# A change to a kernel

A Trainium2 kernel in raw Bass. Each change is traced through the code before it is run; then its result is given, and at the end why.

## The inputs

From the reference program:

~~~python
kernel_name = 'mk_macaron_d1_jaxref_r8_6b26a0'
_drawn_inputs = setup_inputs
def setup_inputs(seed: int=0):
    np.random.seed(seed)
    _w = jnp.asarray
    def _L0_attn_setup():
        import jax, jax.numpy as jnp
        import numpy as np
        HEADS = 8
        BLOCK = 32
        key = jax.random.key(seed)
        ks = jax.random.split(key, 4)
        b, n, d, f = (4, 512, 128, 128)
        x = jax.random.normal(ks[0], (b, n, d), dtype=jnp.float32)
        w_qkv = jax.random.normal(ks[1], (3 * d, d), dtype=jnp.float32) * d ** (-0.5)
        w_out = jax.random.normal(ks[2], (d, d), dtype=jnp.float32) * d ** (-0.5)
        b_out = jnp.zeros((d,), dtype=jnp.float32)
        proj = jax.random.normal(ks[3], (HEADS, d // HEADS, f), dtype=jnp.float32) * (d // HEADS) ** (-0.5)
        return {'x': x, 'w_qkv': w_qkv, 'w_out': w_out, 'b_out': b_out, 'proj': proj}
    _L0_attn_in = _L0_attn_setup()
    def _L0_ffn_setup():
        import jax, jax.numpy as jnp
        import numpy as np
        HIDDEN = 128
        INTER = 512
        key = jax.random.key(seed)
        k1, k2, k3, k4, k5 = jax.random.split(key, 5)
        hidden_states = jax.random.normal(k1, (4, 256, HIDDEN), dtype=jnp.float32)
        W1 = jax.random.normal(k2, (HIDDEN, INTER), dtype=jnp.float32) * (1.0 / np.sqrt(HIDDEN))
        b1 = jax.random.normal(k3, (INTER,), dtype=jnp.float32) * 0.02
        W2 = jax.random.normal(k4, (INTER, HIDDEN), dtype=jnp.float32) * (1.0 / np.sqrt(INTER))
        b2 = jax.random.normal(k5, (HIDDEN,), dtype=jnp.float32) * 0.02
        return {'hidden_states': hidden_states, 'W1': W1, 'b1': b1, 'W2': W2, 'b2': b2}
    _L0_ffn_in = _L0_ffn_setup()
    _d = {'L0_attn_x': _L0_attn_in['x'], 'L0_attn_w_qkv': _L0_attn_in['w_qkv'], 'L0_attn_w_out': _L0_attn_in['w_out'], 'L0_attn_b_out': _L0_attn_in['b_out'], 'L0_attn_proj': _L0_attn_in['proj'], 'L0_ffn_W1': _L0_ffn_in['W1'], 'L0_ffn_b1': _L0_ffn_in['b1'], 'L0_ffn_W2': _L0_ffn_in['W2'], 'L0_ffn_b2': _L0_ffn_in['b2']}
    _x0 = _d['L0_attn_x']
    _d['L0_attn_x'] = jax.random.normal(jax.random.fold_in(jax.random.key(seed), 1), (4, 512, 128), dtype=_x0.dtype)
    del _x0
    return _d
def setup_inputs(seed=0):
    import zlib
    import numpy as np
    out = dict(_drawn_inputs(seed))
    spreads = {'L0_attn_b_out': (0.0, 0.1)}
    factors = {'L0_attn_proj': 4.806, 'L0_ffn_b1': 5.173, 'L0_ffn_b2': 3.11}
    for name, (base, spread) in spreads.items():
        noise = np.random.default_rng([zlib.crc32(name.encode()), seed]).standard_normal(out[name].shape)
        drawn = base * np.exp(spread * noise) if base else spread * noise
        out[name] = jnp.asarray(drawn.astype(out[name].dtype))
    for name, factor in factors.items():
        out[name] = (out[name] * factor).astype(out[name].dtype)
    return out
~~~

## The kernel

This version passes the check below. Parts that the changes do not touch are left out, as marked.

~~~python
from contextlib import ExitStack
import concourse.bass as bass
from concourse import mybir
F32 = mybir.dt.float32
F32R = mybir.dt.float32r
ALU = mybir.AluOpType
ACT = mybir.ActivationFunctionType
P = 128
D = 128
INTER = 512
NI = INTER // P
HEADS = 8
HD = D // HEADS
F = 128
BLOCK = 32
CHUNK = 512
NT = CHUNK // P
NB = P // BLOCK
VW = HD + 1
ROWS = 4 * HD
GROUP = 2
NG = HEADS // GROUP
# ... lines 23 to 25 left out
def macaron_kernel(nc, x, w_qkv, w_out, b_out, proj, W1, b1, W2, b2, out):
    B, N, _ = x.shape
    NC = B * N // CHUNK
    x_chunks = x.rearrange("b n d -> (b n) d").rearrange("(c t p) d -> c p t d", p=P, t=NT)
    out_chunks = out.rearrange("b n d -> (b n) d").rearrange("(c t p) d -> c p t d", p=P, t=NT)
    with ExitStack() as ctx:
        def sb(name, shape, dt=F32):
            return ctx.enter_context(nc.sbuf_tensor(name, shape, dt))
        def sem(name):
            return ctx.enter_context(nc.semaphore(name))
        w1 = sb("w1", [P, INTER])
        w1_hi = sb("w1_hi", [P, INTER], F32R)
        w1_lo = sb("w1_lo", [P, INTER], F32R)
        w2 = sb("w2", [P, NI, D])
# ... lines 40 to 44 left out
        wout_rows = sb("wout_rows", [P, D])
        woutT = sb("woutT", [P, D])
        proj_rows = sb("proj_rows", [ROWS, HEADS, F])
        proj_round = sb("proj_round", [ROWS, HEADS, F], F32R)
        proj_packed = sb("proj_packed", [ROWS + 1, HEADS, F], F32R)
        bias_rows = sb("bias_rows", [NI + 1, D])
        bias_cols = sb("bias_cols", [P, NI + 1])
        bout_bc = sb("bout_bc", [P, D])
# ... lines 53 to 62 stand in the diff
        gap_sq = [sb(f"gap_sq{k}", [P, NT]) for k in range(3)]
        both = [sb(f"both{k}", [P, NT, 2]) for k in range(3)]
        spread = [sb(f"spread{k}", [P, NT]) for k in range(3)]
        mean = [sb(f"mean{k}", [P, NT]) for k in range(3)]
        var_eps = [sb(f"var_eps{k}", [P, NT]) for k in range(3)]
        rstd = [sb(f"rstd{k}", [P, NT]) for k in range(3)]
        xn = [sb(f"xn{k}", [P, NT, D]) for k in range(3)]
        xnT_hi = [sb(f"xnT_hi{k}", [P, CHUNK], F32R) for k in range(3)]
        xnT_lo = [sb(f"xnT_lo{k}", [P, CHUNK], F32R) for k in range(3)]
        hidden = [sb(f"hidden{k}", [P, NI, CHUNK]) for k in range(2)]
        yT = [sb(f"yT{k}", [P, CHUNK]) for k in range(2)]
        qk_hi = sb("qk_hi", [P, 2, CHUNK], F32R)
        qk_lo = sb("qk_lo", [P, 2, CHUNK], F32R)
        qk_packed = sb("qk_packed", [ROWS + 1, 2, HEADS, CHUNK], F32R)
        expo = sb("expo", [P, 2, 2, CHUNK])
        feat = sb("feat", [P, FEAT_BUFS, 2, CHUNK])
        scores_sb = sb("scores_sb", [P, 2, GROUP, NT, BLOCK])
        v_blocks = sb("v_blocks", [P, NT, HEADS, NB, VW])
        z = sb("z", [P, 2, HEADS // 2, NB])
        z_inv = sb("z_inv", [P, 2, HEADS // 2, NB])
# ... lines 83 to 92 stand in the diff
        w_act = sem("w_act")
        consts = sem("consts")
        w_turned = sem("w_turned")
        w_split = sem("w_split")
        turned = [sem(f"turned{k}") for k in range(3)]
        hidden_sum = [sem(f"hidden_sum{k}") for k in range(2)]
        y_sum = [sem(f"y_sum{k}") for k in range(2)]
        y_turned = [sem(f"y_turned{k}") for k in range(2)]
# ... lines 101 to 108 left out
        scores_out = sem("scores_out")
        xn_hi = [sem(f"xn_hi{k}") for k in range(3)]
        hidden_ready = [sem(f"hidden_ready{k}") for k in range(2)]
        y_ready = [sem(f"y_ready{k}") for k in range(2)]
        qk_hi_ready = sem("qk_hi_ready")
        v_ready = sem("v_ready")
        attnT_ready = sem("attnT_ready")
        stat_part = [sem(f"stat_part{k}") for k in range(3)]
        xn_ready = [sem(f"xn_ready{k}") for k in range(3)]
        xn_lo = [sem(f"xn_lo{k}") for k in range(3)]
        feat_ready = sem("feat_ready")
        z_part = sem("z_part")
        attn_ready = sem("attn_ready")
        x1_ready = sem("x1_ready")
        x2_ready = sem("x2_ready")
        x3_ready = sem("x3_ready")
# ... lines 125 to 145 stand in the diff
                    for r in (0, 2 * HD):
                        sp.dma_start(qk_packed[r:r + HD, s, :, :].bitcast(F32),
                                     qk_hi[:, s, :].bitcast(F32)).then_inc(qk_moved, 16)
                wait(sp, qk_lo_ready, c + 1)
                for s in range(2):
                    for r in (HD, 3 * HD):
                        sp.dma_start(qk_packed[r:r + HD, s, :, :].bitcast(F32),
                                     qk_lo[:, s, :].bitcast(F32)).then_inc(qk_moved, 16)
# ... lines 154 to 169 stand in the diff
            sp.wait_ge(stored, 16 * NC)
        @block.tensor
        def _(pe):
            def turn_normed(k, c, bank):
                for t in range(NT):
                    wait(pe, xn_ready[k], NT * c + t + 1)
                    mm = pe.transpose(bank[:, t * P:(t + 1) * P], xn[k][:, t, :], ident[:, :])
                mm.then_inc(turned[k], 1)
            def split_product(bank, w_hi, w_lo, k, tokens=slice(0, CHUNK)):
# ... lines 179 to 193 stand in the diff
                    mm = pe.transpose(bank[:, t * P:(t + 1) * P], yT[k][:, t * P:(t + 1) * P], ident[:, :])
                mm.then_inc(y_turned[k], 1)
            def qk_product(c):
                wait(pe, xn_hi[1], c + 1)
                wait(pe, xn_lo[1], c + 1)
                for s in range(2):
                    mm = split_product(wide[0][:, s, :], wqk_hi[:, s, :], wqk_lo[:, s, :], 1)
                mm.then_inc(qk_sum, 1)
            def v_product(c):
                for t in range(NT):
                    bank, tokens = wide[1][:, 0, t * D:(t + 1) * D], slice(t * P, (t + 1) * P)
                    pe.matmul(bank, xnT_hi[1][:, tokens], wv_hi[:, :], start=True, stop=False)
                    pe.matmul(bank, xnT_hi[1][:, tokens], wv_lo[:, :], start=False, stop=False)
                    mm = pe.matmul(bank, xnT_lo[1][:, tokens], wv_hi[:, :], start=False, stop=True)
                mm.then_inc(v_sum, 1)
            def feature_product(c, h):
                for s in range(2):
                    mm = pe.matmul(wide[h % 2][:, s, :], proj_packed[:, h, :], qk_packed[:, s, h, :],
                                   start=True, stop=True)
                mm.then_inc(t_sum, 1)
# ... lines 214 to 224 stand in the diff
            def mix(c, g):
                wait(pe, scores_out, NG * c + g + 1)
                for hh in range(GROUP):
# ... lines 228 to 234 stand in the diff
                mm.then_inc(mixed, 1)
            def turn_attn(c, bank):
                wait(pe, attn_ready, 2 * c + 2)
                for j in range(NB):
                    mm = pe.transpose(bank[:, j * P:(j + 1) * P],
                                      attn[:, j, :, :].rearrange("p h d -> p (h d)"), ident[:, :])
                mm.then_inc(attn_turned, 1)
            def out_product(c, bank):
                wait(pe, attnT_ready, c + 1)
                for t in range(NT):
                    mm = pe.matmul(bank[:, t * D:(t + 1) * D],
# ... lines 246 to 371 stand in the diff
                wait(act, turned[k], c + 1)
                nc.scalar.copy(xnT_hi[k][:, :], bank).then_inc(xn_hi[k], 1)
            def relu(k, c, i, bank):
                wait(act, hidden_sum[k], NI * c + i + 1)
                nc.scalar.activation(hidden[k][:, i, :], bank, ACT.Relu,
                                     bias=bias_cols[:, i:i + 1]).then_inc(hidden_ready[k], 1)
            def y_out(k, c, bank):
                wait(act, y_sum[k], c + 1)
                nc.scalar.activation(yT[k][:, :], bank, ACT.Identity, bias=bias_cols[:, NI:NI + 1],
                                     scale=0.5).then_inc(y_ready[k], 1)
            def exp(c, h):
                wait(act, t_sum, HEADS * c + h + 1)
                wait(act, feat_ready, HEADS * c + h - 1)
                nc.scalar.activation(expo[:, h % 2, :, :], wide[h % 2][:, :, :], ACT.Exp,
                                     bias=minus_one[:, 0:1]).then_inc(exp_done, 1)
            def scores_copy(c, g):
# ... lines 388 to 394 stand in the diff
                nc.scalar.copy(qk_hi[:, :, :], wide[0][:, :, :]).then_inc(qk_hi_ready, 1)
            def v_copy(c):
                wait(act, v_sum, c + 1)
                wait(act, mixed, NG * c)
                for j in range(NB):
# ... lines 400 to 468 stand in the diff
                base = 4 * c
                for t in range(NT):
                    bn = nc.vector.bn_stats(stats[k][:, t, :], src[:, t, :])
                bn.then_inc(stat_part[k], 1)
                even, odd = stats[k][:, :, 0:3], stats[k][:, :, 3:6]
# ... lines 474 to 479 left out
                nc.vector.tensor_scalar(spread[k][:, :], both[k][:, :, 1], 1.0 / D, EPS, ALU.mult, ALU.add).then_inc(stat_part[k], 1)
# ... lines 481 to 483 left out
            def norm_apply(k, c, src):
                wait(dve, rstd_ready[k], c + 1)
                for t in range(NT):
                    nc.vector.tensor_scalar(xn[k][:, t, :], src[:, t, :], mean[k][:, t:t + 1],
                                            rstd[k][:, t:t + 1], ALU.subtract, ALU.mult).then_inc(xn_ready[k], 1)
            def normed_lo(k, c, bank):
                wait(dve, xn_hi[k], c + 1)
                nc.vector.tensor_tensor(xnT_lo[k][:, :], bank, xnT_hi[k][:, :].bitcast(F32),
                                        ALU.subtract).then_inc(xn_lo[k], 1)
            def feature(c, h):
                wait(dve, exp_done, HEADS * c + h + 1)
                wait(dve, scored, HEADS * c + h + 1 - FEAT_BUFS if h >= FEAT_BUFS else HEADS * c)
                nc.vector.scalar_tensor_tensor(
                    out=feat[:, h % FEAT_BUFS, :, :], in0=expo[:, h % 2, :, :], scalar=1.0,
# ... lines 498 to 504 stand in the diff
                wait(dve, z_part, 4 * c + 2 * half + 1)
                nc.vector.reciprocal(z_inv[:, half, :, :], z[:, half, :, :]).then_inc(z_part, 1)
                wait(dve, z_part, 4 * c + 2 * half + 2)
                wait(dve, attn_turned, c)
                nc.vector.tensor_tensor(
                    attn[:, :, n * half:n * (half + 1), :].rearrange("p j h d -> p h j d"),
# ... lines 511 to 577 stand in the diff
                nc.vector.tensor_copy(wqk_hi[:, s, :].rearrange("p (d h) -> p d h", h=HEADS),
                                      turned_w[:, s, :].rearrange("p (h d) -> p d h", h=HEADS)).then_inc(w_split, 1)
            nc.vector.tensor_copy(wv_hi[:, :], turned_w[:, 2, :]).then_inc(w_split, 1)
            dve.wait_ge(w_split, 5)
            for s in range(2):
                nc.vector.tensor_tensor(wqk_lo[:, s, :].rearrange("p (d h) -> p d h", h=HEADS),
                                        turned_w[:, s, :].rearrange("p (h d) -> p d h", h=HEADS),
                                        wqk_hi[:, s, :].rearrange("p (d h) -> p d h", h=HEADS).bitcast(F32),
                                        ALU.subtract).then_inc(w_split, 1)
            nc.vector.tensor_tensor(wv_lo[:, :], turned_w[:, 2, :], wv_hi[:, :].bitcast(F32),
                                    ALU.subtract).then_inc(w_split, 1)
            nc.vector.tensor_copy(woutT[:, :], turned_w[:, 3, :]).then_inc(w_split, 1)
            dve.wait_ge(w_loaded[W_PROJ], 16 * 4)
            nc.vector.tensor_copy(proj_round[:, :, :], proj_rows[:, :, :]).then_inc(w_split, 1)
            nc.vector.tensor_copy(proj_packed[0:2 * HD, :, :], proj_rows[0:2 * HD, :, :]).then_inc(w_split, 1)
# ... lines 593 to 613 stand in the diff
                wait(pool, stat_part[k], 4 * (c + 1))
                nc.gpsimd.tensor_tensor(rstd[k][:, :], var_eps[k][:, :], minus_half[:, :], ALU.pow).then_inc(rstd_ready[k], 1)
            def add_bout(c):
                wait(pool, x1_ready, c + 1)
                wait(pool, x2_ready, c)
# ... lines 619 to 631 stand in the diff
            pool.wait_ge(pool_set, 2)
# ... lines 633 to 648 stand in the diff
    import numpy as _np
    import concourse.bacc as _bacc
    from concourse import mybir as _mybir
    from concourse.bass_utils import run_bass_kernel_spmd as _run
    nc = _bacc.Bacc("TRN2", target_bir_lowering=False, num_devices=1)
# ... lines 654 to 663 left out
~~~

## The check

Each version is built for the chip and then run in the instruction-level simulator with its race detector on. The run must end, and the outputs must be finite and agree with the reference within bounds. A version can fail by a data race, a semaphore race, a deadlock, NaN or inf, wrong values, a read of memory that it has not written, or a refusal by the build. The simulator fills memory that was never written with NaN and refuses most reads of bytes that still belong to an earlier tile.

## Change 1, to the kernel above

~~~diff
--- before.py
+++ after.py
@@ -53,10 +53,11 @@
         ident = sb("ident", [P, P])
         minus_half = sb("minus_half", [P, NT])
         minus_one = sb("minus_one", [P, 1])
-        x_in = sb("x_in", [P, NT, D])
+        x_in = sb("x_in", [P, NC, NT, D])
         x1 = sb("x1", [P, NT, D])
         x1_bout = sb("x1_bout", [P, NT, D])
         x2 = sb("x2", [P, NT, D])
+        x2_kept = sb("x2_kept", [P, NT, D])
         x3 = sb("x3", [P, NT, D])
         stats = [sb(f"stats{k}", [P, NT, 6]) for k in range(3)]
         gap = [sb(f"gap{k}", [P, NT]) for k in range(3)]
@@ -83,10 +84,12 @@
         attn = sb("attn", [P, NB, HEADS, HD])
         attnT = sb("attnT", [P, NT, NB, BLOCK])
         wide = [ctx.enter_context(nc.psum_tensor(f"wide{i}", [P, 2, CHUNK], F32)) for i in range(2)]
-        S = [ctx.enter_context(nc.psum_tensor(f"S{i}", [P, CHUNK], F32))[:, :] for i in range(2)]
-        O = ctx.enter_context(nc.psum_tensor("O", [P, 2, CHUNK], F32))
+        S = ctx.enter_context(nc.psum_tensor("S", [P, CHUNK], F32))[:, :]
+        O = ctx.enter_context(nc.psum_tensor("O", [P, CHUNK], F32))[:, :]
+        X = [ctx.enter_context(nc.psum_tensor(f"X{i}", [P, CHUNK], F32))[:, :] for i in range(2)]
         w_loaded = [sem(f"w_loaded{i}") for i in range(7)]
-        x_loaded = sem("x_loaded")
+        x_first = sem("x_first")
+        x_rest = sem("x_rest")
         qk_moved = sem("qk_moved")
         stored = sem("stored")
         pool_set = sem("pool_set")
@@ -125,21 +128,19 @@
         qk_lo_ready = sem("qk_lo_ready")
         rstd_ready = [sem(f"rstd_ready{k}") for k in range(3)]
         x1_bout_ready = sem("x1_bout_ready")
+        x2_kept_ready = sem("x2_kept_ready")
         W_W1, W_QKV, W_BIAS, W_W2, W_PROJ, W_OUT, W_BOUT = range(7)
         def wait(eng, semaphore, count):
             if not isinstance(count, int) or count > 0:
                 eng.wait_ge(semaphore, count)
         block = ctx.enter_context(nc.Block())
         def schedule(eng, step):
-            step(0, True, None)
+            step(0, ffn_a=False, prepare=True, ffn_b=False)
             with eng.Fori(1, NC - 1) as c:
-                step(c, True, True)
-            step(NC - 1, None, True)
+                step(c, ffn_a=True, prepare=True, ffn_b=True)
+            step(NC - 1, ffn_a=False, prepare=False, ffn_b=True)
         @block.sync
         def _(sp):
-            def load_x(c):
-                wait(sp, x1_ready, c)
-                sp.dma_start(x_in[:, :, :], x_chunks[c]).then_inc(x_loaded, 16)
             def move_qk(c):
                 wait(sp, qk_hi_ready, c + 1)
                 for s in range(2):
@@ -154,16 +155,17 @@
             def store(c):
                 wait(sp, x3_ready, c + 1)
                 sp.dma_start(out_chunks[c], x3[:, :, :]).then_inc(stored, 16)
-            def step(c, ffn_a, ffn_b):
-                if ffn_a is not None:
-                    load_x(c + 1)
+            def step(c, ffn_a, prepare, ffn_b):
+                if prepare:
                     move_qk(c + 1)
-                if ffn_b is not None:
+                if ffn_b:
                     store(c - 1)
-            load_x(0)
+            sp.dma_start(x_in[:, 0, :, :], x_chunks[0]).then_inc(x_first, 16)
             sp.dma_start(w1[:, :], W1).then_inc(w_loaded[W_W1], 16)
             sp.dma_start(wqkv_rows[:, :, :], w_qkv.rearrange("(s r) d -> r s d", s=3)).then_inc(w_loaded[W_QKV], 16)
             sp.dma_start(w2[:, :, :], W2.rearrange("(i p) d -> p i d", p=P)).then_inc(w_loaded[W_W2], 16)
+            for c in range(1, NC):
+                sp.dma_start(x_in[:, c, :, :], x_chunks[c]).then_inc(x_rest, 16)
             move_qk(0)
             schedule(sp, step)
             store(NC - 1)
@@ -179,15 +181,14 @@
                 pe.matmul(bank, w_hi, xnT_hi[k][:, tokens], start=True, stop=False)
                 pe.matmul(bank, w_lo, xnT_hi[k][:, tokens], start=False, stop=False)
                 return pe.matmul(bank, w_hi, xnT_lo[k][:, tokens], start=False, stop=True)
-            def ffn_up(k, half, pair):
-                for i in range(2):
-                    cols = slice((2 * half + i) * P, (2 * half + i + 1) * P)
-                    split_product(pair[:, i, :], w1_hi[:, cols], w1_lo[:, cols], 2 * k).then_inc(hidden_sum[k], 1)
-            def ffn_down(k, c, bank):
-                for i in range(NI):
-                    wait(pe, hidden_ready[k], NI * c + i + 1)
-                    mm = pe.matmul(bank, w2[:, i, :], hidden[k][:, i, :], start=(i == 0), stop=(i == NI - 1))
-                mm.then_inc(y_sum[k], 1)
+            def ffn_up(k, i, bank):
+                cols = slice(i * P, (i + 1) * P)
+                split_product(bank, w1_hi[:, cols], w1_lo[:, cols], 2 * k).then_inc(hidden_sum[k], 1)
+            def ffn_down(k, c, i, bank):
+                wait(pe, hidden_ready[k], NI * c + i + 1)
+                mm = pe.matmul(bank, w2[:, i, :], hidden[k][:, i, :], start=(i == 0), stop=(i == NI - 1))
+                if i == NI - 1:
+                    mm.then_inc(y_sum[k], 1)
             def turn_y(k, c, bank):
                 wait(pe, y_ready[k], c + 1)
                 for t in range(NT):
@@ -214,11 +215,13 @@
             def score(c, h):
                 g = h // GROUP
                 wait(pe, feat_ready, HEADS * c + h + 1)
+                if h and h % GROUP == 0:
+                    wait(pe, scores_out, NG * c + h // GROUP)
                 for t in range(NT):
                     for j in range(NB):
                         tok = slice(t * P + j * BLOCK, t * P + (j + 1) * BLOCK)
                         col = ((h % GROUP) * NT + t) * BLOCK
-                        mm = pe.matmul(S[g % 2][j * BLOCK:(j + 1) * BLOCK, col:col + BLOCK],
+                        mm = pe.matmul(S[j * BLOCK:(j + 1) * BLOCK, col:col + BLOCK],
                                        feat[:, h % FEAT_BUFS, 1, tok], feat[:, h % FEAT_BUFS, 0, tok],
                                        start=True, stop=True)
                 mm.then_inc(scored, 1)
@@ -228,7 +231,7 @@
                     h = g * GROUP + hh
                     col = (h % (HEADS // 2)) * NB * VW
                     for t in range(NT):
-                        mm = pe.matmul(O[t * BLOCK:(t + 1) * BLOCK, h // (HEADS // 2), col:col + NB * VW],
+                        mm = pe.matmul(O[t * BLOCK:(t + 1) * BLOCK, col:col + NB * VW],
                                        scores_sb[:, g % 2, hh, t, :],
                                        v_blocks[:, t, h, :, :].rearrange("p j w -> p (j w)"),
                                        start=True, stop=True)
@@ -246,126 +249,130 @@
                                    attnT[:, t, :, :].rearrange("p j q -> p (j q)"), woutT[:, :],
                                    start=True, stop=True)
                 mm.then_inc(out_sum, 1)
-            def step(c, ffn_a, ffn_b):
-                O0, O1 = O[:, 0, :], O[:, 1, :]
+            def ffn_a_early(c):
+                wait(pe, xn_lo[0], c + 1)
+                for i in range(NI):
+                    if i >= 2:
+                        wait(pe, hidden_ready[0], NI * c + i - 1)
+                    ffn_up(0, i, X[i % 2])
+                wait(pe, hidden_ready[0], NI * c + 3)
+                for i in range(NI):
+                    ffn_down(0, c, i, X[0])
+                turn_y(0, c, X[1])
+            def step(c, ffn_a, prepare, ffn_b):
                 wait(pe, qk_moved, 8 * 16 * (c + 1))
-                wait(pe, qk_lo_ready, c + 1)
                 feature_product(c, 0)
+                if ffn_b:
+                    turn_normed(2, c - 1, X[0])
                 wait(pe, v_ready, NB * (c + 1))
                 feature_product(c, 1)
-                wait(pe, x2_ready, c)
+                if ffn_a:
+                    turn_normed(0, c + 1, X[1])
                 score(c, 0)
                 wait(pe, feat_ready, HEADS * c + 1)
                 feature_product(c, 2)
+                if ffn_a:
+                    wait(pe, xn_lo[2], c)
+                    wait(pe, xn_lo[0], c + 2)
+                    ffn_up(0, 0, X[0])
+                    ffn_up(0, 1, X[1])
                 score(c, 1)
-                if ffn_b is not None:
-                    turn_normed(2, c - 1, O1)
                 wait(pe, feat_ready, HEADS * c + 2)
                 feature_product(c, 3)
-                wait(pe, attnT_ready, c)
+                if ffn_a:
+                    wait(pe, hidden_ready[0], NI * (c + 1) + 1)
+                    ffn_up(0, 2, X[0])
+                    wait(pe, hidden_ready[0], NI * (c + 1) + 2)
+                    ffn_up(0, 3, X[1])
                 score(c, 2)
-                if ffn_a is not None:
-                    wait(pe, xn_lo[2], c)
-                    turn_normed(0, c + 1, O1)
+                wait(pe, x2_ready, c)
+                mix(c, 0)
                 wait(pe, feat_ready, HEADS * c + 3)
                 feature_product(c, 4)
+                if ffn_a:
+                    wait(pe, hidden_ready[0], NI * (c + 1) + 3)
+                    ffn_down(0, c + 1, 0, X[0])
+                    ffn_down(0, c + 1, 1, X[0])
                 score(c, 3)
-                if ffn_a is not None:
-                    wait(pe, xn_lo[0], c + 2)
-                    wait(pe, feat_ready, HEADS * c + 4)
-                    ffn_up(0, 0, wide[1])
-                mix(c, 0)
-                if ffn_a is not None:
-                    wait(pe, feat_ready, HEADS * c + 5)
-                    ffn_up(0, 1, wide[0])
-                    wait(pe, hidden_ready[0], NI * (c + 1) + 2)
-                else:
-                    wait(pe, feat_ready, HEADS * c + 4)
+                wait(pe, feat_ready, HEADS * c + 4)
                 feature_product(c, 5)
-                wait(pe, scores_out, NG * c + 1)
+                if ffn_a:
+                    ffn_down(0, c + 1, 2, X[0])
+                    ffn_down(0, c + 1, 3, X[0])
                 score(c, 4)
-                if ffn_a is not None:
-                    wait(pe, hidden_ready[0], NI * (c + 1) + 4)
-                else:
-                    wait(pe, feat_ready, HEADS * c + 5)
+                mix(c, 1)
+                wait(pe, feat_ready, HEADS * c + 5)
                 feature_product(c, 6)
+                if ffn_a:
+                    turn_y(0, c + 1, X[1])
                 score(c, 5)
-                if ffn_a is not None:
-                    ffn_down(0, c + 1, O1)
-                mix(c, 1)
+                if ffn_b:
+                    wait(pe, xn_lo[2], c)
+                    ffn_up(1, 0, X[0])
                 wait(pe, feat_ready, HEADS * c + 6)
                 feature_product(c, 7)
-                wait(pe, scores_out, NG * c + 2)
                 score(c, 6)
-                if ffn_a is not None:
-                    turn_y(0, c + 1, O1)
+                wait(pe, attn_ready, 2 * c + 1)
+                mix(c, 2)
+                if ffn_b:
+                    if ffn_a:
+                        wait(pe, x1_ready, c + 2)
+                    ffn_up(1, 1, X[1])
                 score(c, 7)
-                if ffn_a is not None:
-                    wait(pe, x1_ready, c + 2)
-                else:
-                    wait(pe, xn_lo[2], c)
-                mix(c, 2)
-                if ffn_b is not None:
-                    wait(pe, xn_lo[2], c)
+                if ffn_b:
+                    wait(pe, hidden_ready[1], NI * (c - 1) + 1)
+                    ffn_up(1, 2, X[0])
+                    wait(pe, hidden_ready[1], NI * (c - 1) + 2)
+                    ffn_up(1, 3, X[1])
+                mix(c, 3)
+                if prepare:
+                    if ffn_b:
+                        wait(pe, hidden_ready[1], NI * (c - 1) + 3)
+                    turn_normed(1, c + 1, X[0])
                     wait(pe, feat_ready, HEADS * c + 7)
-                    ffn_up(1, 0, wide[0])
+                    qk_product(c + 1)
+                if ffn_b:
+                    wait(pe, hidden_ready[1], NI * c)
+                turn_attn(c, X[1])
+                if prepare:
                     wait(pe, feat_ready, HEADS * c + 8)
-                    ffn_up(1, 1, wide[1])
-                mix(c, 3)
-                if ffn_a is not None:
-                    wait(pe, scores_out, NG * c + 3)
-                    turn_normed(1, c + 1, S[0])
-                    if ffn_b is not None:
-                        wait(pe, hidden_ready[1], NI * (c - 1) + 2)
-                    else:
-                        wait(pe, feat_ready, HEADS * c + 7)
-                    qk_product(c + 1)
-                wait(pe, scores_out, NG * c + 4)
-                turn_attn(c, S[1])
-                if ffn_b is not None:
-                    ffn_down(1, c - 1, O1)
-                out_product(c, O0)
-                if ffn_a is not None:
-                    if ffn_b is not None:
-                        wait(pe, hidden_ready[1], NI * c)
-                    else:
-                        wait(pe, feat_ready, HEADS * c + 8)
                     v_product(c + 1)
-                if ffn_b is not None:
-                    wait(pe, xn_lo[1], c + 2 if ffn_a is not None else c + 1)
-                    wait(pe, scores_out, NG * c + 3)
-                    turn_y(1, c - 1, S[0])
+                out_product(c, O)
+                if ffn_b:
+                    for i in range(NI):
+                        ffn_down(1, c - 1, i, X[0])
+                    turn_y(1, c - 1, X[1])
             pe.wait_ge(consts, 1)
-            turn_normed(0, 0, O[:, 1, :])
             pe.wait_ge(w_loaded[W_BIAS], 32)
-            pe.transpose(S[0][:, 0:NI + 1], bias_rows[:, :], ident[0:NI + 1, 0:NI + 1]).then_inc(w_turned, 1)
+            pe.transpose(S[:, 0:NI + 1], bias_rows[:, :], ident[0:NI + 1, 0:NI + 1]).then_inc(w_turned, 1)
+            turn_normed(0, 0, X[1])
             pe.wait_ge(w_loaded[W_QKV], 16)
             for s in range(3):
                 pe.transpose(wide[1][:, 0, s * D:(s + 1) * D], wqkv_rows[:, s, :], ident[:, :])
             pe.wait_ge(w_loaded[W_OUT], 16)
             pe.transpose(wide[1][:, 0, 3 * D:4 * D], wout_rows[:, :], ident[:, :]).then_inc(w_turned, 1)
             pe.wait_ge(w_split, 2)
-            pe.wait_ge(xn_lo[0], 1)
-            ffn_up(0, 0, wide[0])
+            pe.wait_ge(w_loaded[W_W2], 16)
+            ffn_a_early(0)
+            turn_normed(1, 0, X[0])
             pe.wait_ge(w_split, 9)
-            ffn_up(0, 1, wide[1])
-            pe.wait_ge(w_loaded[W_W2], 16)
-            ffn_down(0, 0, O[:, 1, :])
-            turn_y(0, 0, O[:, 0, :])
-            turn_normed(1, 0, S[0])
             qk_product(0)
             v_product(0)
-            pe.wait_ge(w_split, 14)
-            pe.wait_ge(consts, 6)
+            pe.wait_ge(x1_ready, 1)
+            turn_normed(0, 1, X[1])
+            ffn_a_early(1)
+            pe.wait_ge(w_split, 13)
+            pe.wait_ge(consts, 7)
             schedule(pe, step)
-            pe.wait_ge(y_ready[1], NC - 1)
-            turn_normed(2, NC - 1, O[:, 1, :])
+            turn_normed(2, NC - 1, X[0])
             pe.wait_ge(xn_lo[2], NC)
-            ffn_up(1, 0, wide[0])
-            ffn_up(1, 1, wide[1])
-            pe.wait_ge(x2_ready, NC)
-            ffn_down(1, NC - 1, O[:, 0, :])
-            turn_y(1, NC - 1, O[:, 1, :])
+            ffn_up(1, 0, wide[0][:, 0, :])
+            ffn_up(1, 1, wide[0][:, 1, :])
+            ffn_up(1, 2, wide[1][:, 0, :])
+            ffn_up(1, 3, wide[1][:, 1, :])
+            for i in range(NI):
+                ffn_down(1, NC - 1, i, X[0])
+            turn_y(1, NC - 1, O)
         @block.scalar
         def _(act):
             def normed_hi(k, c, bank):
@@ -388,7 +395,7 @@
                 wait(act, scored, HEADS * c + GROUP * (g + 1))
                 wait(act, mixed, NG * c + g - 1)
                 nc.scalar.copy(scores_sb[:, g % 2, :, :, :].rearrange("p h t q -> p (h t q)"),
-                               S[g % 2][:, 0:GROUP * NT * BLOCK]).then_inc(scores_out, 1)
+                               S[:, 0:GROUP * NT * BLOCK]).then_inc(scores_out, 1)
             def qk_copy(c):
                 wait(act, qk_sum, c + 1)
                 wait(act, qk_moved, 8 * 16 * c)
@@ -400,69 +407,78 @@
                     rows = slice(j * BLOCK, (j + 1) * BLOCK)
                     nc.scalar.copy(v_blocks[rows, :, :, j, 0:HD].rearrange("p t h d -> p (t h) d"),
                                    wide[1][rows, 0, :].rearrange("p (th d) -> p th d", d=HD)).then_inc(v_ready, 1)
-            def step(c, ffn_a, ffn_b):
-                exp(c, 0)
-                exp(c, 1)
-                exp(c, 2)
-                scores_copy(c, 0)
-                if ffn_b is not None:
-                    normed_hi(2, c - 1, O[:, 1, :])
-                exp(c, 3)
-                if ffn_a is not None:
-                    normed_hi(0, c + 1, O[:, 1, :])
-                exp(c, 4)
-                scores_copy(c, 1)
-                if ffn_a is not None:
-                    relu(0, c + 1, 0, wide[1][:, 0, :])
-                    relu(0, c + 1, 1, wide[1][:, 1, :])
-                    relu(0, c + 1, 2, wide[0][:, 0, :])
-                    relu(0, c + 1, 3, wide[0][:, 1, :])
-                exp(c, 5)
-                exp(c, 6)
-                scores_copy(c, 2)
-                if ffn_a is not None:
-                    y_out(0, c + 1, O[:, 1, :])
-                exp(c, 7)
-                scores_copy(c, 3)
-                if ffn_b is not None:
-                    relu(1, c - 1, 0, wide[0][:, 0, :])
-                    relu(1, c - 1, 1, wide[0][:, 1, :])
-                    relu(1, c - 1, 2, wide[1][:, 0, :])
-                    relu(1, c - 1, 3, wide[1][:, 1, :])
-                if ffn_a is not None:
-                    normed_hi(1, c + 1, S[0][:, :])
-                    qk_copy(c + 1)
+            def attn_copy(c):
                 wait(act, attn_turned, c + 1)
                 wait(act, out_sum, c)
                 nc.scalar.copy(attnT[:, :, :, :].rearrange("p t j q -> p j t q"),
-                               S[1][:, :].rearrange("p (j t q) -> p j t q", j=NB, t=NT)).then_inc(attnT_ready, 1)
-                if ffn_b is not None:
-                    y_out(1, c - 1, O[:, 1, :])
-                if ffn_a is not None:
+                               X[1].rearrange("p (j t q) -> p j t q", j=NB, t=NT)).then_inc(attnT_ready, 1)
+            def step(c, ffn_a, prepare, ffn_b):
+                exp(c, 0)
+                if ffn_b:
+                    normed_hi(2, c - 1, X[0])
+                exp(c, 1)
+                if ffn_a:
+                    normed_hi(0, c + 1, X[1])
+                exp(c, 2)
+                if ffn_a:
+                    relu(0, c + 1, 0, X[0])
+                    relu(0, c + 1, 1, X[1])
+                scores_copy(c, 0)
+                exp(c, 3)
+                if ffn_a:
+                    relu(0, c + 1, 2, X[0])
+                    relu(0, c + 1, 3, X[1])
+                exp(c, 4)
+                scores_copy(c, 1)
+                exp(c, 5)
+                if ffn_a:
+                    y_out(0, c + 1, X[0])
+                exp(c, 6)
+                scores_copy(c, 2)
+                if ffn_b:
+                    relu(1, c - 1, 0, X[0])
+                exp(c, 7)
+                if ffn_b:
+                    relu(1, c - 1, 1, X[1])
+                scores_copy(c, 3)
+                if ffn_b:
+                    relu(1, c - 1, 2, X[0])
+                    relu(1, c - 1, 3, X[1])
+                if prepare:
+                    normed_hi(1, c + 1, X[0])
+                    qk_copy(c + 1)
+                attn_copy(c)
+                if prepare:
                     v_copy(c + 1)
+                if ffn_b:
+                    y_out(1, c - 1, X[0])
             act.dma_start(bias_rows[0:NI, :], b1.rearrange("(i p) -> i p", p=P)).then_inc(w_loaded[W_BIAS], 16)
             act.dma_start(bias_rows[NI:NI + 1, :], b2.rearrange("(a d) -> a d", a=1)).then_inc(w_loaded[W_BIAS], 16)
             act.dma_start(wout_rows[:, :], w_out).then_inc(w_loaded[W_OUT], 16)
             for r in range(0, ROWS, HD):
                 act.dma_start(proj_rows[r:r + HD, :, :], proj.rearrange("h d f -> d h f")).then_inc(w_loaded[W_PROJ], 16)
             act.dma_start(bout_bc[:, :], b_out.rearrange("(a d) -> a d", a=1).broadcast_to([P, D])).then_inc(w_loaded[W_BOUT], 16)
-            normed_hi(0, 0, O[:, 1, :])
             act.wait_ge(w_turned, 1)
-            nc.scalar.copy(bias_cols[:, 0:NI], S[0][:, 0:NI])
-            nc.scalar.mul(bias_cols[:, NI:NI + 1], S[0][:, NI:NI + 1], 0.5).then_inc(w_act, 1)
+            nc.scalar.copy(bias_cols[:, 0:NI], S[:, 0:NI])
+            nc.scalar.mul(bias_cols[:, NI:NI + 1], S[:, NI:NI + 1], 0.5).then_inc(w_act, 1)
+            normed_hi(0, 0, X[1])
             act.wait_ge(w_act, 1)
             for i in range(NI):
-                relu(0, 0, i, wide[i // 2][:, i % 2, :])
-            y_out(0, 0, O[:, 1, :])
-            normed_hi(1, 0, S[0][:, :])
+                relu(0, 0, i, X[i % 2])
+            y_out(0, 0, X[0])
+            normed_hi(1, 0, X[0])
             qk_copy(0)
-            act.wait_ge(consts, 6)
+            act.wait_ge(consts, 7)
             v_copy(0)
+            normed_hi(0, 1, X[1])
+            for i in range(NI):
+                relu(0, 1, i, X[i % 2])
+            y_out(0, 1, X[0])
             schedule(act, step)
-            normed_hi(2, NC - 1, O[:, 1, :])
+            normed_hi(2, NC - 1, X[0])
             for i in range(NI):
                 relu(1, NC - 1, i, wide[i // 2][:, i % 2, :])
-            y_out(1, NC - 1, O[:, 0, :])
+            y_out(1, NC - 1, X[0])
         @block.vector
         def _(dve):
             def norm_stats(k, c, src):
@@ -498,7 +514,7 @@
                     in1=wide[h % 2][:, :, :], op0=ALU.min, op1=ALU.max).then_inc(feat_ready, 1)
             def divide(c, half):
                 n = HEADS // 2
-                sums = O[:, half, 0:n * NB * VW].rearrange("p (h j w) -> p h j w", h=n, j=NB)
+                sums = O[:, 0:n * NB * VW].rearrange("p (h j w) -> p h j w", h=n, j=NB)
                 wait(dve, mixed, NG * c + 2 * (half + 1))
                 nc.vector.tensor_scalar(z[:, half, :, :], sums[:, :, :, HD], Z_EPS, None,
                                         ALU.add).then_inc(z_part, 1)
@@ -511,67 +527,66 @@
                     sums[:, :, :, 0:HD],
                     z_inv[:, half, :, :].rearrange("p h (j a) -> p h j a", a=1).broadcast_to([P, n, NB, HD]),
                     ALU.mult).then_inc(attn_ready, 1)
-            def step(c, ffn_a, ffn_b):
-                O0, O1 = O[:, 0, :], O[:, 1, :]
+            def step(c, ffn_a, prepare, ffn_b):
+                if ffn_b:
+                    norm_apply(2, c - 1, x2)
+                if ffn_a:
+                    norm_stats(0, c + 1, x_in[:, c + 1, :, :])
                 feature(c, 0)
-                if ffn_b is not None:
-                    norm_apply(2, c - 1, x2)
+                if ffn_b:
+                    normed_lo(2, c - 1, X[0])
+                if ffn_a:
+                    norm_apply(0, c + 1, x_in[:, c + 1, :, :])
                 feature(c, 1)
-                if ffn_a is not None:
-                    wait(dve, x_loaded, 16 * (c + 2))
-                    norm_stats(0, c + 1, x_in)
-                feature(c, 2)
-                if ffn_a is not None:
-                    norm_apply(0, c + 1, x_in)
-                if ffn_b is not None:
-                    normed_lo(2, c - 1, O1)
-                feature(c, 3)
-                if ffn_a is not None:
-                    normed_lo(0, c + 1, O1)
-                feature(c, 4)
-                feature(c, 5)
+                if ffn_a:
+                    normed_lo(0, c + 1, X[1])
+                for h in range(2, 6):
+                    feature(c, h)
+                divide(c, 0)
                 feature(c, 6)
-                divide(c, 0)
+                if ffn_a:
+                    ffn_a_residual(c + 1)
+                    norm_stats(1, c + 1, x1)
                 feature(c, 7)
-                if ffn_a is not None:
-                    wait(dve, y_turned[0], c + 2)
-                    wait(dve, x1_bout_ready, c + 1)
-                    add_residual(x1, x_in, O1, x1_ready)
-                    wait(dve, x1_ready, c + 2)
-                    norm_stats(1, c + 1, x1)
+                if prepare:
                     norm_apply(1, c + 1, x1)
                 divide(c, 1)
-                if ffn_a is not None:
-                    normed_lo(1, c + 1, S[0][:, :])
+                if prepare:
+                    normed_lo(1, c + 1, X[0])
                     qk_lo_part(c + 1)
                 wait(dve, out_sum, c + 1)
                 wait(dve, x1_bout_ready, c + 1)
-                if ffn_b is not None:
-                    wait(dve, y_turned[1], c)
-                    if ffn_a is None:
-                        wait(dve, stored, 16 * (c - 1))
-                    add_residual(x3, x2, S[0], x3_ready)
-                wait(dve, x3_ready, c)
-                add_residual(x2, x1_bout, O0, x2_ready)
+                if ffn_b:
+                    wait(dve, x2_kept_ready, c)
+                add_residual(x2, x1_bout, O, x2_ready)
                 wait(dve, x2_ready, c + 1)
                 norm_stats(2, c, x2)
+                if ffn_b:
+                    wait(dve, y_turned[1], c)
+                    if not prepare:
+                        wait(dve, stored, 16 * (c - 1))
+                    add_residual(x3, x2_kept, X[1], x3_ready)
+            def ffn_a_residual(c):
+                wait(dve, y_turned[0], c + 1)
+                wait(dve, x1_bout_ready, c)
+                add_residual(x1, x_in[:, c, :, :], X[1], x1_ready)
+                wait(dve, x1_ready, c + 1)
             def add_residual(dst, src, bank, ready):
-                nc.vector.tensor_tensor(dst[:, :, :].rearrange("p t d -> p (t d)"),
-                                        src[:, :, :].rearrange("p t d -> p (t d)"), bank,
+                nc.vector.tensor_tensor(dst[:, :, :], src[:, :, :], bank.rearrange("p (t d) -> p t d", d=D),
                                         ALU.add).then_inc(ready, 1)
             def qk_lo_part(c):
                 wait(dve, qk_hi_ready, c + 1)
                 wait(dve, qk_moved, 8 * 16 * c)
                 nc.vector.tensor_tensor(qk_lo[:, :, :], wide[0][:, :, :], qk_hi[:, :, :].bitcast(F32),
                                         ALU.subtract).then_inc(qk_lo_ready, 1)
-            dve.wait_ge(x_loaded, 16)
-            norm_stats(0, 0, x_in)
+            dve.wait_ge(x_first, 16)
+            norm_stats(0, 0, x_in[:, 0, :, :])
             dve.wait_ge(w_loaded[W_W1], 16)
             nc.vector.tensor_copy(w1_hi[:, :], w1[:, :]).then_inc(w_split, 1)
             dve.wait_ge(w_split, 1)
             nc.vector.tensor_tensor(w1_lo[:, :], w1[:, :], w1_hi[:, :].bitcast(F32), ALU.subtract).then_inc(w_split, 1)
-            norm_apply(0, 0, x_in)
-            normed_lo(0, 0, O[:, 1, :])
+            norm_apply(0, 0, x_in[:, 0, :, :])
+            normed_lo(0, 0, X[1])
             dve.wait_ge(w_turned, 2)
             turned_w = wide[1][:, 0, :].rearrange("p (s c) -> p s c", c=D)
             for s in range(2):
@@ -593,21 +608,24 @@
             dve.wait_ge(w_split, 10)
             nc.vector.tensor_tensor(proj_packed[2 * HD:ROWS, :, :], proj_rows[2 * HD:ROWS, :, :],
                                     proj_round[2 * HD:ROWS, :, :].bitcast(F32), ALU.subtract).then_inc(w_split, 1)
-            nc.vector.memset(proj_packed[ROWS:ROWS + 1, :, :].bitcast(F32), 1.0).then_inc(w_split, 1)
-            nc.vector.memset(qk_packed[ROWS:ROWS + 1, :, :, :].bitcast(F32), 1.0).then_inc(w_split, 1)
-            dve.wait_ge(y_turned[0], 1)
-            add_residual(x1, x_in, O[:, 0, :], x1_ready)
-            dve.wait_ge(x1_ready, 1)
+            dve.wait_ge(x_rest, 16 * (NC - 1))
+            norm_stats(0, 1, x_in[:, 1, :, :])
+            ffn_a_residual(0)
             norm_stats(1, 0, x1)
+            norm_apply(0, 1, x_in[:, 1, :, :])
             norm_apply(1, 0, x1)
-            normed_lo(1, 0, S[0][:, :])
+            normed_lo(1, 0, X[0])
             qk_lo_part(0)
+            normed_lo(0, 1, X[1])
+            ffn_a_residual(1)
+            norm_stats(1, 1, x1)
             schedule(dve, step)
             norm_apply(2, NC - 1, x2)
-            normed_lo(2, NC - 1, O[:, 1, :])
+            normed_lo(2, NC - 1, X[0])
             dve.wait_ge(y_turned[1], NC)
+            dve.wait_ge(x2_kept_ready, NC)
             dve.wait_ge(stored, 16 * (NC - 1))
-            add_residual(x3, x2, O[:, 1, :], x3_ready)
+            add_residual(x3, x2_kept, O, x3_ready)
         @block.gpsimd
         def _(pool):
             def reciprocal_root(k, c):
@@ -619,13 +637,19 @@
                 nc.gpsimd.tensor_tensor(x1_bout[:, :, :], x1[:, :, :],
                                         bout_bc[:, :].rearrange("p (a d) -> p a d", a=1).broadcast_to([P, NT, D]),
                                         ALU.add).then_inc(x1_bout_ready, 1)
-            def step(c, ffn_a, ffn_b):
-                if ffn_a is not None:
+            def keep_x2(c):
+                nc.gpsimd.tensor_copy(x2_kept[:, :, :], x2[:, :, :]).then_inc(x2_kept_ready, 1)
+            def step(c, ffn_a, prepare, ffn_b):
+                if ffn_a:
                     reciprocal_root(0, c + 1)
+                if ffn_b:
+                    keep_x2(c - 1)
+                if ffn_a:
                     reciprocal_root(1, c + 1)
+                reciprocal_root(2, c)
+                if prepare:
                     add_bout(c + 1)
-                reciprocal_root(2, c)
-                if ffn_b is not None:
+                if ffn_b:
                     wait(pool, stored, 16 * c)
             nc.gpsimd.memset(minus_half[:, :], -0.5).then_inc(pool_set, 1)
             nc.gpsimd.memset(ident[:, :], 0.0).then_inc(pool_set, 1)
@@ -633,16 +657,23 @@
             nc.gpsimd.affine_select(out=ident[:, :], in_=ident[:, :], compare_op=ALU.not_equal, fill=1.0,
                                     base=0, pattern=[[-1, P]], channel_multiplier=1).then_inc(consts, 1)
             reciprocal_root(0, 0)
-            nc.gpsimd.memset(minus_one[:, :], -1.0)
+            nc.gpsimd.memset(minus_one[:, :], -1.0).then_inc(pool_set, 1)
+            pool.wait_ge(pool_set, 3)
+            nc.gpsimd.memset(proj_packed[ROWS:ROWS + 1, :, :].bitcast(F32), 1.0)
+            nc.gpsimd.memset(qk_packed[ROWS:ROWS + 1, :, :, :].bitcast(F32), 1.0).then_inc(consts, 1)
+            pool.wait_ge(consts, 2)
             nc.gpsimd.memset(v_blocks[:, :, :, :, :], 0.0).then_inc(consts, 1)
-            pool.wait_ge(consts, 2)
+            pool.wait_ge(consts, 3)
             for j in range(NB):
                 nc.gpsimd.memset(v_blocks[j * BLOCK:(j + 1) * BLOCK, :, :, j, HD:VW], 1.0).then_inc(consts, 1)
-                pool.wait_ge(consts, 3 + j)
+                pool.wait_ge(consts, 4 + j)
             pool.wait_ge(w_loaded[W_BOUT], 16)
+            reciprocal_root(0, 1)
             reciprocal_root(1, 0)
             add_bout(0)
+            reciprocal_root(1, 1)
             schedule(pool, step)
+            keep_x2(NC - 1)
 _INS = ['L0_attn_x', 'L0_attn_w_qkv', 'L0_attn_w_out', 'L0_attn_b_out', 'L0_attn_proj',
         'L0_ffn_W1', 'L0_ffn_b1', 'L0_ffn_W2', 'L0_ffn_b2']
 def kernel(**inputs):
~~~

### Trace

1. Hunks in order.
 - SBUF: `x_in` becomes `[P, NC, NT, D]`, and `x2_kept` is new.
 - PSUM: `S` and `O` become one bank each, with new `X[0]` and `X[1]`. Semaphores `x_first` and `x_rest` replace `x_loaded`, and `x2_kept_ready` is new.
 - `schedule`: flags `ffn_a`, `prepare`, `ffn_b`.
 - SP: all x chunks loaded at the start.
 - PE: `ffn_up` and `ffn_down` work per slice; `score` and `mix` use single banks; `ffn_a_early` is new; step and prologue are rewritten, with `w_split` 14 -> 13 and `consts` 6 -> 7.
 - ACT: reordered over `X`, with `attn_copy` and `consts` 7.
 - DVE: step reordered, `ffn_a_residual` added, two memsets with `w_split` increments removed.
 - Pool: `keep_x2`, those two memsets on `consts`, extra roots for chunk 1.

2. Space. B·N = 4·512, so NC = 4. `x_in` is 4·4·128·4 B = 8 KiB per partition against 2 KiB, and `x2_kept` adds 2 KiB, so growth is 8 KiB. Among the largest printed buffers are `qk_packed` 32 KiB, `hidden` 16 KiB, and `xnT_hi` plus `xnT_lo` 12 KiB, far from the trn2 capacity. PSUM: `wide` 2·2 = 4 banks, S 1, O 1, X 2, eight in all, which is exactly what exists.

3. Input loads. `x_first` receives 16 from one DMA and is awaited at 16. `x_rest` receives 3·16 = 48 and is awaited only at `16 * (NC - 1)` = 48, its full sum, so no partial count can satisfy it. Each chunk has its own slot, so losing `wait(sp, x1_ready, c)` exposes no overwrite.

4. Pool constants. `affine_select` brings `consts` to 1. `minus_one` takes `pool_set` to 3, and `pool.wait_ge(pool_set, 3)` follows. The `proj_packed` and `qk_packed` row memsets give `consts` 2, `v_blocks` gives 3, and the loop over j gives 4, 5, 6, 7 with waits `4 + j`. PE and ACT wait for 7, which is reached. The memset of `proj_packed` carries no increment of its own; it and the next one both touch only partition ROWS = 64, which one Q7 core owns, and that core goes to its next instruction after finishing its share. This count agrees.

5. `w_split`, whose increments lost two. Question: does `pe.wait_ge(w_split, 13)` still get 13? All increments are on DVE, counted in order:
 - `w1_hi`: 1
 - `w1_lo`: 2
 - `wqk_hi`, s = 0, 1: 3, 4
 - `wv_hi`: 5 (agrees with `dve.wait_ge(w_split, 5)`)
 - `wqk_lo`, s = 0, 1: 6, 7
 - `wv_lo`: 8
 - `woutT`: 9 (agrees with the PE wait of 9)
 - `proj_round`: 10 (agrees with `dve.wait_ge(w_split, 10)`)
 - `proj_packed[0:2 * HD]`: 11
 - `proj_packed[2 * HD:ROWS]`: 12

 Formerly the two memsets gave 13 and 14, matching the old `pe.wait_ge(w_split, 14)`. Both are removed, and the Pool replacements increment `consts`. The prologue lines run without a gap from old line 578 to 593 and on through the diff. The gaps left out elsewhere are constants, declarations, the inside of `norm_stats` and the host wrapper. `norm_stats` runs for k = 0 before `w1_hi` and again for chunks 0 to 3; an increment there would have upset the old waits of 1, 5, 9 and 10 as exact guards, and its visible signals go to `stat_part`. The final value is 12.

6. Consequence. The PE queue runs in order: the wait for 13 stands after `ffn_a_early(1)` and before `schedule(pe, step)`. No `feature_product` is issued, so `t_sum` stays 0. ACT stops in `exp(0, 0)` on `t_sum` >= 1, and DVE stops in `feature(0, 0)` on `exp_done` >= 1. Pool waits in `reciprocal_root(2, 0)`, and SP waits in `move_qk(1)` for `qk_hi_ready` 2. None of them increments `w_split`.

7. Does anything fail earlier in the prologue? X[1] takes `turn_normed(0, 0)`; `ffn_a_early(0)` waits `xn_lo[0]` >= 1, and `normed_lo` itself follows `xn_hi`, so both readers of X[1] are done. For i = 2 the wait is `hidden_ready[0]` >= 1, for i = 3 it is >= 2, and before `ffn_down` into X[0] it is >= 3. `turn_y` into X[1] waits `y_ready`, after all four relus. `turn_normed(1, 0, X[0])` follows that same `y_ready` wait, so `y_out` has finished reading X[0]. No bank clash there.

8. Second pass of the prologue. `turn_normed(0, 1, X[1])` stands behind `x1_ready` >= 1, after the residual's read of X[1]. `ffn_a_early(1)` writes X[0] after `qk_product(0)` waited for `xn_hi[1]` and `xn_lo[1]`, the two readers. `norm_apply(0, 1)` overwrites `xn[0]` after DVE waited `y_turned[0]` >= 1, behind the chunk 0 transposes on PE. `ffn_a_residual(1)` overwrites `x1` only after `x1_bout_ready` >= 1. Pool's order, root(0,1), root(1,0), `add_bout(0)`, root(1,1), matches the DVE order of stats, so no earlier cycle forms. `wide[1]` is reused by `v_product(0)` behind `w_split` >= 9, which covers the weight copies.

9. Removed step wait on `qk_lo_ready`. `qk_moved` >= 128·(c + 1) needs all eight DMAs of chunk c, four of which SP issues only after `qk_lo_ready` c + 1, so the order survives. In any case the step is not reached.

10. Operands. Pool touches only SBUF in `keep_x2`, and the residual takes one PSUM input. `x_in[:, c + 1, :, :]` uses the loop register on SBUF; the Trainium skill states no bar to register-held offsets. A refusal or a step-level race remains possible but not shown.

11. Forecast. The wait for 13 against a total of 12 holds on every schedule and comes before the first step, while the prologue accesses ahead of it are ordered. The expected first failure is PE waiting for ever, with the other four queues behind it.

Verdict before the run: it deadlocks (chance of passing: 3 in 100).

### Result

The version deadlocked.

~~~text
DeadlockException: Deadlock detected!
simulate(): machine quiescent with 11 timeline(s) still parked — deadlock:
  The program has branches, so an instruction said to be still to come may never run.
  Core 0: PE is stuck at I-230 (EventSemaphore, just before kernel.py:212): w_split (Sem115) is 12 and must be >= 13. Everything found on this core that adds to it has run; DVE I-1472 (TensorTensor, kernel.py:609) is the last in program order.
  Core 0: PL is stuck at I-1893 (TensorTensor, kernel.py:633): stat_part2 (Sem146) is 0 and must be >= 4. DVE I-1586 (BNStats, kernel.py:487) would add 1, but comes 31 instructions after I-1537, where DVE is stuck; 11 more instructions would add to it.
  Core 0: ACT is stuck at I-1188 (Activation, kernel.py:392): t_sum (Sem127) is 0 and must be >= 1. PE I-232 (Matmult, kernel.py:212) would add 1, but comes 2 instructions after I-230, where PE is stuck; 23 more instructions would add to it.
  Core 0: SP is stuck at I-70 (DMACopy, kernel.py:148): qk_hi_ready (Sem141) is 1 and must be >= 2. ACT 
~~~

## Trying a fix

Step 5 found this fault. The message's PE line repeats its numbers: `w_split` is 12, the wait wants 13, and everything that adds to it has run. The threshold must drop by two from 14; the moved memsets stay guarded by `pe.wait_ge(consts, 7)`.

~~~diff
--- before.py
+++ after.py
@@ -362,5 +362,5 @@
             turn_normed(0, 1, X[1])
             ffn_a_early(1)
-            pe.wait_ge(w_split, 13)
+            pe.wait_ge(w_split, 12)
             pe.wait_ge(consts, 7)
             schedule(pe, step)
~~~

Twelve is the full sum, so PE still waits for the last `proj_packed` rows, and `consts` 7 covers both rows of ones. The new risk is the step code, which has never run. Recounted over all four steps, the reuses of `X`, `S`, `O` and `wide` stand behind their readers, and `x2_kept` is rewritten only after the store that follows its last reader. A second fault hidden there is possible but looks unlikely. Chance of passing: 88 in 100.

The patched version passed the check.

The run confirms that PE gets past the wait and that the four steps and the epilogue finish with right outputs and no race reported; the patched version was not run on a chip. The patch cures the fault: 12 is the full sum, so no copy goes unawaited. It gives up no overlap and no part of the change. The moved thresholds on `consts`, 7 on PE and ACT and `4 + j` on Pool, need no mending.

## Why change 1 failed

A wait for at least a count cannot end when the count exceeds the sum of all increments that the code can run on that semaphore; here that rule follows from the code alone. Before the change, the sum equalled the threshold, so the wait ended with the last of the two memsets. A chip would hang too: the Trainium skill on debugging hangs names an unsatisfiable semaphore wait as a cause.

The trace in hindsight. Step 5 decided the case and step 6 named the chain behind it. The clause in step 5 that the Pool replacements increment `consts` is loose: as step 4 says, only the second of them does. Step 5 also inferred that the unprinted lines inside `norm_stats` hold no `w_split` increment, and the count in the message bears that out. Step 10 left a refusal or a step-level race open; the build accepted the kernel, and the patched version met no race in the simulator.

To carry over. When a change moves or removes increments, recount what each semaphore concerned can still reach and compare it with every wait on that semaphore.
